# A change to a kernel

A Trainium2 kernel in Tile for eight cores. Each change is traced through the code before it is run; then its result is given, and at the end why.

## The inputs

From the reference program:

~~~python
kernel_name = 'mk_perceiver_d1_seqx_r4_73dd31'
~~~

The reference program's inputs, by name, type and shape, before any split over the cores:

~~~text
x: bfloat16 [1, 128, 512]
ctx_2048: bfloat16 [1, 12544, 512]
mask_BxS2_ff1: bfloat16 [1, 12544]
L0_xattn_Wq: bfloat16 [512, 512]
L0_xattn_bq: bfloat16 [512]
L0_xattn_Wk: bfloat16 [512, 512]
L0_xattn_bk: bfloat16 [512]
L0_xattn_Wv: bfloat16 [512, 512]
L0_xattn_bv: bfloat16 [512]
L0_xattn_Wqf: bfloat16 [64, 32]
L0_xattn_Wkf: bfloat16 [64, 32]
L0_xattn_Wo: bfloat16 [512, 512]
L0_xattn_bo: bfloat16 [512]
L0_attn_w_qkv: bfloat16 [1536, 512]
L0_attn_w_swiglu: bfloat16 [4096, 512]
L0_attn_w_out: bfloat16 [512, 2048]
L0_ffn_w_router: bfloat16 [2, 512]
L0_ffn_w_fc: bfloat16 [2, 2048, 512]
L0_ffn_w_proj: bfloat16 [2, 512, 2048]
~~~

## The kernel

This version passes the check below. Lines that stand in the diff are not repeated here, as marked.

~~~python
# ... lines 1 to 3 stand in the diff
AF = mybir.ActivationFunctionType
OP = mybir.AluOpType
BF = mybir.dt.bfloat16
F32 = mybir.dt.float32
# ... lines 8 to 16 stand in the diff
    return {
        "x": (None, CORES, None),
        "ctx_2048": (None, CORES, None),
        "mask_BxS2_ff1": (None, CORES),
        "L0_xattn_Wq": (CORES, None),
        "L0_xattn_bq": (CORES,),
        "L0_xattn_bv": (CORES,),
        "L0_attn_w_out": (None, CORES),
        "L0_ffn_w_fc": (None, CORES, None),
        "L0_ffn_w_proj": (None, None, CORES),
    }
def kernel(tc, ins, outs):
    nc = tc.nc
    x_in = ins["x"][0]
    ctx = ins["ctx_2048"][0]
    mask = ins["mask_BxS2_ff1"]
    pid = nc.sync.partition_id()
    with (
        tc.sbuf_pool(name="sb", bufs=1) as sb,
# ... lines 36 to 41 stand in the diff
        idb = sb.tile([128, 128], BF, name="idb")
        make_identity(nc, idb[:])
        idf = sb.tile([128, 128], F32, name="idf")
        make_identity(nc, idf[:])
        ones = sb.tile([128, 128], BF, name="ones")
        nc.gpsimd.memset(ones[:], 1.0 / 512.0)
        tri = sb.tile([128, 128], BF, name="tri")
        make_upper_triangular(nc, tri[:], 1.0, True)
        kvs = sb.tile([128, 8, 66], BF, name="kvs")
        nc.gpsimd.memset(kvs[:], 0.0)
        def const_col(val, name):
            t = sb.tile([128, 1], F32, name=name)
            nc.gpsimd.memset(t[:], val)
            return t
# ... lines 56 to 64 stand in the diff
        def blocks_T(dst, X):
            nc.vector.transpose(
# ... lines 67 to 115 stand in the diff
        wout_n = sb.tile([128, 4, 256], BF, name="wout_n")
        nc.sync.dma_start(out=wout_n[:], in_=ins["L0_attn_w_out"][:, :].rearrange("(m p) h -> p m h", p=128))
# ... lines 118 to 308 stand in the diff
        oT = sb.tile([64, 128], BF, name="oT")
# ... lines 310 to 324 stand in the diff
        ss = sb.tile([128, 2], F32, name="ss")
        junk = sb.tile([128, 2, 64], F32, name="junk")
        for s in range(2):
# ... lines 328 to 366 stand in the diff
            for hc in range(2):
                for k in range(4):
# ... lines 369 to 414 stand in the diff
        for e in range(2):
            for hc in range(2):
# ... lines 417 to 436 stand in the diff
        for e in range(2):
            for hc in range(2):
                nc.tensor.matmul(pp[e][:], aT[:, e, hc], pjT[:, e, hc], start=(hc == 0), stop=(hc == 1))
        f0 = sb.tile([128, 512], F32, name="f0")
        nc.scalar.activation(f0[:], pp[0][:], AF.Copy, scale=gt[:, 0:1])
        fs = sb.tile([128, 512], BF, name="fs")
# ... lines 443 to 453 stand in the diff
        nc.scalar.copy(ob[:, 256:512], pout[:, 256:512])
        oa = sb.tile([128, 512], BF, name="oa")
        exchange(oa[:], ob[:], repeat="R t f -> S (R t) f")
        nc.sync.dma_start(out=outs[0][0], in_=oa[:])
~~~

## The check

Each version is built for the chip and then run in the instruction-level simulator with its race detector on. The run must end, and the outputs must be finite and agree with the reference within bounds. A version can fail by a data race, a semaphore race, a deadlock, NaN or inf, wrong values, a read of memory that it has not written, or a refusal by the build. The simulator fills memory that was never written with NaN and refuses most reads of bytes that still belong to an earlier tile. Tile gives a tile its slot at its first write; tiles of one tag take their slots in the order in which the code first writes them, while other ready work may be reordered; a deadlock over slots is found when the kernel is built.

## Change 1, to the kernel above

~~~diff
--- before.py
+++ after.py
@@ -1,3 +1,4 @@
+from contextlib import ExitStack
 import concourse.bass as bass
 from concourse import mybir
 from concourse.masks import make_identity, make_upper_triangular
@@ -8,9 +9,7 @@
 GROUPS = [list(range(8))]
 CORES = ("core_a", "core_b", "hbm")
 NTOK = 1568
-SB = 256
-NSB = 6
-REM = 32
+UNITS = (128, 256, 256, 32, 256, 256, 256, 128)
 EPS_LN = 1e-5
 EPS_RMS = 1.1920929e-07
 def input_shard_spec():
@@ -36,6 +35,7 @@
         tc.psum_pool(name="ps", bufs=1) as ps,
         nc.allow_non_contiguous_dma(reason="small vectors"),
         nc.allow_low_precision(reason="zeros and ones"),
+        ExitStack() as stack,
     ):
         def bank(tag, shape, dt=F32):
             return ps.tile(shape, dt, tag=tag, name=tag)
@@ -56,9 +56,11 @@
         eps_ln = const_col(EPS_LN, "eps_ln")
         eps_lr = const_col(EPS_RMS * EPS_LN, "eps_lr")
         eps_rm = const_col(EPS_RMS, "eps_rm")
-        def load_blocks(dst, src):
+        eps_y = const_col(1e-6, "eps_y")
+        def load_blocks(dst, src, engines=None):
             for i in range(4):
-                nc.sync.dma_start(
+                eng = nc.sync if engines is None else engines[i % len(engines)]
+                eng.dma_start(
                     out=dst[32 * i:32 * i + 32],
                     in_=src[:, 128 * i:128 * i + 128].rearrange("(j b) e -> b j e", b=32),
                 )
@@ -67,49 +69,79 @@
                 dst.rearrange("p c (j b) -> p j c b", b=32),
                 X.rearrange("p j (a c) -> p j c a", c=4),
             )
-        xg = []
-        def load_ctx(s):
-            X = sb.tile([128, SB // 32, 128], BF, name=f"xg{s}")
-            load_blocks(X, ctx[s * SB:(s + 1) * SB])
-            xg.append(X)
-        load_ctx(0)
+        def col4(ap, c):
+            return ap.rearrange("p (j c) -> p c j", c=4)[:, c]
+        starts = [sum(UNITS[:u]) for u in range(len(UNITS))]
+        xg = [sb.tile([128, n // 32, 128], BF, name=f"xg{u}") for u, n in enumerate(UNITS)]
+        ct = [sb.tile([128, 4, n], BF, name=f"ct{u}") for u, n in enumerate(UNITS)]
+        def load_ctx(u, engines=None):
+            load_blocks(xg[u], ctx[starts[u]:starts[u] + UNITS[u]], engines)
         wk_n = sb.tile([128, 4, 512], BF, name="wk_n")
-        for m in range(4):
-            nc.sync.dma_start(out=wk_n[:, m], in_=ins["L0_xattn_Wk"][128 * m:128 * m + 128])
+        def load_wk(eng, m):
+            eng.dma_start(out=wk_n[:, m], in_=ins["L0_xattn_Wk"][128 * m:128 * m + 128])
         wkf_n = sb.tile([64, 4, 32], BF, name="wkf_n")
-        nc.sync.dma_start(out=wkf_n[:, 0], in_=ins["L0_xattn_Wkf"][:, :])
         wqf_n = sb.tile([64, 2, 32], BF, name="wqf_n")
-        nc.sync.dma_start(out=wqf_n[:, 0], in_=ins["L0_xattn_Wqf"][:, :])
         rows = sb.tile([32, 128], BF, name="rows")
         nc.gpsimd.memset(rows[:], 0.0)
-        nc.sync.dma_start(out=rows[0:4, :], in_=ins["L0_xattn_bk"][:].rearrange("(m p) -> m p", p=128))
-        nc.sync.dma_start(out=rows[4:16, :], in_=mask[0, 0:1536].rearrange("(t p) -> t p", p=128))
-        nc.sync.dma_start(out=rows[16:17, 0:32], in_=mask[0:1, 1536:1568])
-        bo_c = sb.tile([128, 4], BF, name="bo_c")
-        nc.sync.dma_start(out=bo_c[:], in_=ins["L0_xattn_bo"][:].rearrange("(p c) -> p c", c=4))
-        wv_n = sb.tile([128, 4, 512], BF, name="wv_n")
-        for m in range(4):
-            nc.sync.dma_start(out=wv_n[:, m], in_=ins["L0_xattn_Wv"][128 * m:128 * m + 128])
-        load_ctx(1)
-        xrem = sb.tile([128, 1, 128], BF, name="xrem")
-        load_blocks(xrem, ctx[NSB * SB:NTOK])
+        nc.gpsimd.dma_start(out=wkf_n[:, 0], in_=ins["L0_xattn_Wkf"][:, :])
+        nc.gpsimd.dma_start(out=rows[0:4, :], in_=ins["L0_xattn_bk"][:].rearrange("(m p) -> m p", p=128))
+        tiles = []
+        for u, n in enumerate(UNITS):
+            for o in range(0, n, 128):
+                tiles.append((starts[u] + o, min(128, n)))
+        full_runs = []
+        for k, (t0, n) in enumerate(tiles):
+            if n == 128:
+                if full_runs and full_runs[-1][1] == k:
+                    full_runs[-1][1] = k + 1
+                else:
+                    full_runs.append([k, k + 1])
+            else:
+                krem = k
+                nc.gpsimd.dma_start(
+                    out=rows[4 + k:5 + k, :].rearrange("o (r a) -> o r a", r=4),
+                    in_=mask[0:1, t0:t0 + 32].rearrange("o (r a) -> o r a", r=1).to_broadcast([1, 4, 32]),
+                )
+        for k0, k1 in full_runs:
+            t0 = tiles[k0][0]
+            nc.gpsimd.dma_start(
+                out=rows[4 + k0:4 + k1, :],
+                in_=mask[0, t0:t0 + 128 * (k1 - k0)].rearrange("(t p) -> t p", p=128),
+            )
+        nc.gpsimd.dma_start(out=wqf_n[:, 0], in_=ins["L0_xattn_Wqf"][:, :])
         x_own = sb.tile([16, 512], BF, name="x_own")
-        nc.sync.dma_start(out=x_own[:], in_=x_in[:, :])
+        nc.gpsimd.dma_start(out=x_own[:], in_=x_in[:, :])
         bq_c = sb.tile([64, 1], BF, name="bq_c")
-        nc.sync.dma_start(out=bq_c[:], in_=ins["L0_xattn_bq"][:].rearrange("(p o) -> p o", o=1))
+        nc.gpsimd.dma_start(out=bq_c[:], in_=ins["L0_xattn_bq"][:].rearrange("(p o) -> p o", o=1))
         bv_b = sb.tile([128, 64], BF, name="bv_b")
-        nc.sync.dma_start(
+        nc.gpsimd.dma_start(
             out=bv_b[:], in_=ins["L0_xattn_bv"][:].rearrange("(o f) -> o f", o=1).to_broadcast([128, 64])
         )
+        bo_c = sb.tile([128, 4], BF, name="bo_c")
+        nc.gpsimd.dma_start(out=bo_c[:], in_=ins["L0_xattn_bo"][:].rearrange("(p c) -> p c", c=4))
+        rt_n = sb.tile([2, 512], BF, name="rt_n")
+        nc.gpsimd.dma_start(out=rt_n[:], in_=ins["L0_ffn_w_router"][:, :])
+        load_wk(nc.sync, 0)
+        load_ctx(0, (nc.scalar, nc.sync))
+        load_wk(nc.scalar, 1)
+        load_wk(nc.sync, 2)
+        load_wk(nc.scalar, 3)
+        wv_x = sb.tile([128, 16, 128], BF, name="wv_x")
+        load_blocks(wv_x, ins["L0_xattn_Wv"])
+        load_ctx(1)
+        load_ctx(2)
+        load_ctx(3)
         wq_x = sb.tile([128, 2, 128], BF, name="wq_x")
         load_blocks(wq_x, ins["L0_xattn_Wq"])
-        for s in range(2, NSB):
-            load_ctx(s)
+        load_ctx(4)
         wo_x = sb.tile([128, 16, 128], BF, name="wo_x")
         load_blocks(wo_x, ins["L0_xattn_Wo"])
+        load_ctx(5)
         qkv_x = sb.tile([128, 6, 128], BF, name="qkv_x")
         for t in range(3):
             load_blocks(qkv_x[:, 2 * t:2 * t + 2], ins["L0_attn_w_qkv"][bass.ds(pid * 64 + 512 * t, 64)])
+        load_ctx(6)
+        load_ctx(7)
         sw_x = sb.tile([128, 16, 128], BF, name="sw_x")
         for t in range(2):
             load_blocks(sw_x[:, 8 * t:8 * t + 8], ins["L0_attn_w_swiglu"][bass.ds(pid * 256 + 2048 * t, 256)])
@@ -118,191 +150,237 @@
         fc_x = sb.tile([128, 16, 128], BF, name="fc_x")
         for e in range(2):
             load_blocks(fc_x[:, 8 * e:8 * e + 8], ins["L0_ffn_w_fc"][e])
-        rt_n = sb.tile([2, 512], BF, name="rt_n")
-        nc.sync.dma_start(out=rt_n[:], in_=ins["L0_ffn_w_router"][:, :])
         pj_n = sb.tile([128, 2, 4, 256], BF, name="pj_n")
         for e in range(2):
             nc.sync.dma_start(
                 out=pj_n[:, e], in_=ins["L0_ffn_w_proj"][e].rearrange("(m p) h -> p m h", p=128)
             )
-        def pi_cols(ap, c):
-            return ap.rearrange("p (j c) -> p c j", c=4)[:, c]
-        wkT = sb.tile([128, 4, 512], BF, name="wkT")
-        wvT = sb.tile([128, 4, 512], BF, name="wvT")
-        ct = [sb.tile([128, 4, SB], BF, name=f"ct{s}") for s in range(NSB)]
-        ctr = sb.tile([128, 4, REM], BF, name="ctr")
-        blocks_T(ct[0], xg[0])
-        for m in range(2):
-            nc.vector.tensor_copy(wkf_n[:, 1 + m], wkf_n[:, 0])
-        nc.vector.tensor_copy(wkf_n[:, 3], wkf_n[:, 0])
-        nc.vector.tensor_copy(wqf_n[:, 1], wqf_n[:, 0])
-        tpi = 0
-        def proj_T(dst, nat, m, copy):
-            t = bank("tp", [128, 4, 128], BF)
-            for c in range(4):
-                nc.tensor.transpose(t[:, c], pi_cols(nat[:, m], c), idb[:])
-            copy(dst[:, :, 128 * m:128 * m + 128], t[:])
-        for m in range(4):
-            proj_T(wkT, wk_n, m, nc.scalar.copy if m % 2 == 0 else nc.vector.tensor_copy)
-        t = bank("tp", [128, 4, 128], BF)
-        nc.tensor.transpose(t[:, 0, 0:64], wkf_n[:].rearrange("p r d -> p (r d)"), idb[0:64, 0:64])
-        nc.tensor.transpose(t[0:64, 1, 0:64], wqf_n[:].rearrange("p r d -> p (r d)"), idb[0:64, 0:64])
-        nc.tensor.transpose(t[:, 2, 0:32], rows[:], idb[0:32, 0:32])
-        wkfT = sb.tile([128, 64], BF, name="wkfT")
-        nc.vector.tensor_copy(wkfT[:], t[:, 0, 0:64])
-        wqfT = sb.tile([64, 64], BF, name="wqfT")
-        nc.vector.tensor_copy(wqfT[:], t[0:64, 1, 0:64])
-        cols = sb.tile([128, 32], F32, name="cols")
-        nc.vector.tensor_copy(cols[:], t[:, 2, 0:32])
-        for m in range(4):
-            proj_T(wvT, wv_n, m, nc.scalar.copy if m % 2 == 0 else nc.vector.tensor_copy)
-        va = sb.tile([128, 13, 16, 33], BF, name="va")
-        for k in range(13):
-            n = 128 if k < 12 else REM
-            nc.gpsimd.tensor_copy(va[0:n, k, :, 32], cols[0:n, 4 + k:5 + k].to_broadcast([n, 16]))
-        def norm_T(xT, name, scale, eps, residual=False):
-            xx = sb.tile([128, 4, 2, 16], BF, name=name + "_xx")
-            nc.vector.tensor_copy(xx[:, :, 0], xT)
-            nc.scalar.activation(xx[:, :, 1], xT, AF.Square)
-            st = bank("tp", [128, 2, 16])
-            for c in range(4):
-                nc.tensor.matmul(st[:], ones[:], xx[:, c], start=(c == 0), stop=(c == 3))
-            mean = sb.tile([128, 16], F32, name=name + "_mean")
-            nc.vector.tensor_copy(mean[:], st[:, 0])
-            var = sb.tile([128, 16], F32, name=name + "_var")
-            nc.vector.tensor_tensor(var[:], mean[:], mean[:], OP.mult)
-            nc.vector.tensor_tensor(var[:], st[:, 1], var[:], OP.subtract)
-            var0 = sb.tile([128, 16], F32, name=name + "_var0")
-            nc.vector.tensor_scalar(var0[:], var[:], 0.0, None, OP.max)
-            xc = sb.tile([128, 4, 16], F32, name=name + "_xc")
-            nc.vector.tensor_tensor(xc[:], xT, mean[:].rearrange("p (o t) -> p o t", o=1).to_broadcast([128, 4, 16]), OP.subtract)
-            nc.scalar.activation(var[:], var0[:], AF.Ln, scale=scale, bias=eps[:])
-            nc.scalar.activation(var[:], var[:], AF.Exp, scale=-0.5)
-            xn = sb.tile([128, 4, 16], BF, name=name + "_xn")
-            nc.vector.tensor_tensor(xn[:], xc[:], var[:].rearrange("p (o t) -> p o t", o=1).to_broadcast([128, 4, 16]), OP.mult)
-            if not residual:
-                return xn
-            v2 = sb.tile([128, 16], F32, name=name + "_v2")
-            nc.scalar.activation(v2[:], var0[:], AF.Ln, bias=eps_ln[:])
-            nc.scalar.activation(v2[:], v2[:], AF.Exp, scale=-0.5)
-            xr = sb.tile([128, 4, 16], F32, name=name + "_xr")
-            nc.gpsimd.tensor_tensor(xr[:], xc[:], v2[:].rearrange("p (o t) -> p o t", o=1).to_broadcast([128, 4, 16]), OP.mult)
-            nc.gpsimd.tensor_tensor(xr[:], xr[:], xT, OP.add)
-            return xn, xr
         def exchange(dst, src, **pattern):
             with tc.collective(replica_groups=GROUPS, shared_outs=[dst], sems=1) as cc:
                 (recv,) = cc.sems
                 inc = cc.remote_dma_broadcast_einops(dst, src, remote_sem=recv, **pattern)
                 cc.wait_inc(recv, inc, acquire=[dst])
-        kt = [sb.tile([128, 4, SB], BF, name=f"kt{s}") for s in range(2)]
+        def bc4(ap):
+            return ap.rearrange("p (o t) -> p o t", o=1).to_broadcast([128, 4, 16])
+        stack.enter_context(tc.manual_schedule(engines={
+            mybir.EngineType.PE, mybir.EngineType.Activation, mybir.EngineType.DVE}))
+        nc.scalar.preload_act_table_set("natural_log_exp_and_others")
+        wkT = sb.tile([128, 4, 512], BF, name="wkT")
+        wvT = sb.tile([128, 4, 512], BF, name="wvT")
+        wkfT = sb.tile([128, 64], BF, name="wkfT")
+        wqfT = sb.tile([64, 64], BF, name="wqfT")
+        cols = sb.tile([128, 32], F32, name="cols")
+        def proj_T(dst, nat, m, tag, copy):
+            t = bank(tag, [128, 4, 128], BF)
+            for c in range(4):
+                nc.tensor.transpose(t[:, c], col4(nat[:, m], c), idb[:])
+            copy(dst[:, :, 128 * m:128 * m + 128], t[:])
+        for m in range(3):
+            nc.vector.tensor_copy(wkf_n[:, 1 + m], wkf_n[:, 0])
+        proj_T(wkT, wk_n, 0, "kp0", nc.scalar.copy)
+        blocks_T(ct[0], xg[0])
+        t = bank("tp", [128, 4, 128], BF)
+        nc.tensor.transpose(t[:, 0, 0:64], wkf_n[:].rearrange("p r d -> p (r d)"), idb[0:64, 0:64])
+        nc.tensor.transpose(t[:, 2, 0:32], rows[:], idb[0:32, 0:32])
+        nc.vector.tensor_copy(cols[:], t[:, 2, 0:32])
+        proj_T(wkT, wk_n, 1, "kp1", nc.scalar.copy)
+        proj_T(wkT, wk_n, 2, "kp2", nc.vector.tensor_copy)
+        nc.vector.tensor_copy(wkfT[:], t[:, 0, 0:64])
+        proj_T(wkT, wk_n, 3, "kp3", nc.scalar.copy)
+        va = sb.tile([128, len(tiles), 16, 33], BF, name="va")
+        nc.gpsimd.memset(va[32:128, krem, :, 32], 0.0)
+        for k, (t0, n) in enumerate(tiles):
+            nc.gpsimd.tensor_copy(va[0:n, k, :, 32], cols[0:n, 4 + k:5 + k].to_broadcast([n, 16]))
+        kt = [sb.tile([128, 4, 256], BF, name=f"kt{s}") for s in range(2)]
         kp = [sb.tile([128, 2, 16, 64], BF, name=f"kp{s}") for s in range(2)]
         kvp = bank("kv", [128, 8, 33])
         state = {"first": True}
-        def emit_K(s, half, ctT, n, ktT):
-            p = bank("kt", [128, 2, SB])
+        def emit_K(u, half):
+            n, ktT = UNITS[u], kt[u % 2]
+            p = bank("kt", [128, 2, 256])
             for mm in range(2):
                 m = 2 * half + mm
                 for c in range(4):
-                    nc.tensor.matmul(p[:, mm, :n], wkT[:, c, 128 * m:128 * m + 128], ctT[:, c, :n],
+                    nc.tensor.matmul(p[:, mm, :n], wkT[:, c, 128 * m:128 * m + 128], ct[u][:, c, :n],
                                      start=(c == 0), stop=(c == 3))
             for mm in range(2):
                 m = 2 * half + mm
-                nc.scalar.activation(ktT[:, m, :n], p[:, mm, :n], AF.Identity, bias=cols[:, m:m + 1])
-        def emit_V(k, ctT, off, n):
+                if n == 32:
+                    nc.scalar.activation(
+                        ktT[:, m, 0:128].rearrange("p (r a) -> p r a", r=4),
+                        p[:, mm, 0:32].rearrange("p (r a) -> p r a", r=1).to_broadcast([128, 4, 32]),
+                        AF.Identity, bias=cols[:, m:m + 1])
+                else:
+                    nc.scalar.activation(ktT[:, m, :n], p[:, mm, :n], AF.Identity, bias=cols[:, m:m + 1])
+        def emit_V(u, i):
+            n = UNITS[u]
+            k = tiles.index((starts[u] + 128 * i, min(128, n)))
             p = bank("v", [128, 512])
             for c in range(4):
-                nc.tensor.matmul(p[:n], ctT[:, c, off:off + n], wvT[:, c], start=(c == 0), stop=(c == 3))
-            nc.vector.tensor_scalar(va[0:n, k, :, 0:32], p[:n].rearrange("p (h d) -> p h d", d=32),
-                                    cols[0:n, 4 + k:5 + k], None, OP.mult)
-        def emit_kp(ktT, kpT, nt, n):
+                if n == 32:
+                    nc.tensor.matmul(p[32 * c:32 * c + 32], ct[u][:, c, 0:32], wvT[:, c], start=True, stop=True)
+                else:
+                    nc.tensor.matmul(p[:], ct[u][:, c, 128 * i:128 * i + 128], wvT[:, c], start=(c == 0), stop=(c == 3))
+            nc.vector.tensor_scalar(va[:, k, :, 0:32], p[:].rearrange("p (h d) -> p h d", d=32),
+                                    cols[:, 4 + k:5 + k], None, OP.mult)
+        def emit_kp(u, split):
+            nt = max(1, UNITS[u] // 128)
+            ktT, kpT = kt[u % 2], kp[u % 2]
             pb = [bank(f"kp{i}", [128, 2, 4, 64]) for i in range(4)]
             for t in range(nt):
                 for m in range(4):
                     for i in range(4):
-                        nc.tensor.matmul(pb[i][:n, t, m], ktT[32 * i:32 * i + 32, m, 128 * t:128 * t + n],
+                        nc.tensor.matmul(pb[i][:, t, m], ktT[32 * i:32 * i + 32, m, 128 * t:128 * t + 128],
                                          wkfT[32 * i:32 * i + 32, :], start=True, stop=True)
             for i in range(4):
-                o = kpT[:n].rearrange("p t (m i) f -> p t m i f", i=4)[:, 0:nt, :, i]
-                nc.scalar.activation(o, pb[i][:n, 0:nt], AF.Relu)
-        def emit_kv(kpT, nt, n, k0, last):
+                o = kpT[:].rearrange("p t (m i) f -> p t m i f", i=4)[:, 0:nt, :, i]
+                if split and i % 2:
+                    nc.vector.tensor_scalar(o, pb[i][:, 0:nt], 0.0, None, OP.max)
+                else:
+                    nc.scalar.activation(o, pb[i][:, 0:nt], AF.Relu)
+        def emit_kv(u):
+            nt, kpT = max(1, UNITS[u] // 128), kp[u % 2]
             for t in range(nt):
+                k = tiles.index((starts[u] + 128 * t, min(128, UNITS[u])))
                 for h in range(16):
                     r, odd = h // 2, h % 2
-                    fin = last and t == nt - 1
-                    nc.tensor.matmul(kvp[64 * odd:64 * odd + 64, r], kpT[:n, t, h], va[0:n, k0 + t, h],
-                                     start=state["first"] and r == 0, stop=fin,
+                    nc.tensor.matmul(kvp[64 * odd:64 * odd + 64, r], kpT[:, t, h], va[:, k, h],
+                                     start=state["first"] and r == 0, stop=u == len(UNITS) - 1,
                                      skip_group_check=True)
                 state["first"] = False
-        units = [(ct[s], SB, 2, 128, 2 * s) for s in range(NSB)]
-        units.insert(2, (ctr, REM, 1, REM, 12))
-        src = [xg[s] for s in range(NSB)]
-        src.insert(2, xrem)
-        prev = None
-        with tc.manual_schedule(engines={mybir.EngineType.PE}):
-            for u, (ctT, n, nt, tn, k0) in enumerate(units):
-                if u + 1 < len(units):
-                    blocks_T(units[u + 1][0], src[u + 1])
-                ktT, kpT = kt[u % 2], kp[u % 2]
-                emit_K(u, 0, ctT, n, ktT)
-                emit_V(k0, ctT, 0, tn)
-                emit_K(u, 1, ctT, n, ktT)
-                if prev is not None:
-                    emit_kv(*prev, False)
-                emit_kp(ktT, kpT, nt, tn)
-                if nt == 2:
-                    emit_V(k0 + 1, ctT, 128, tn)
-                prev = (kpT, nt, tn, k0)
-            emit_kv(*prev, True)
-        t = bank("tp", [128, 4, 16], BF)
-        for c in range(4):
-            nc.tensor.transpose(t[:, c], pi_cols(x_own[:], c), idb[0:16, 0:16])
         xT = sb.tile([128, 4, 16], F32, name="xT")
-        nc.vector.tensor_copy(xT[:], t[:])
-        xn0 = norm_T(xT[:], "n0", 1.0, eps_ln)
+        xb = sb.tile([128, 4, 16], F32, name="xb")
+        def norm_a(xT, name):
+            x16 = sb.tile([128, 4, 16], BF, name=name + "_x16")
+            nc.vector.tensor_copy(x16[:], xT)
+            return x16
+        def norm_b(xT, x16, name):
+            st = bank("tp", [128, 16])
+            for c in range(4):
+                nc.tensor.matmul(st[:], ones[:], x16[:, c], start=(c == 0), stop=(c == 3))
+            xc = sb.tile([128, 4, 16], F32, name=name + "_xc")
+            nc.vector.tensor_tensor(xc[:], xT, bc4(st[:]), OP.subtract)
+            xq = sb.tile([128, 4, 16], BF, name=name + "_xq")
+            nc.scalar.activation(xq[:], xc[:], AF.Square)
+            return xc, xq
+        def norm_c(xc, xq, name, scale, eps, residual=None):
+            vr = bank("tp", [128, 16])
+            for c in range(4):
+                nc.tensor.matmul(vr[:], ones[:], xq[:, c], start=(c == 0), stop=(c == 3))
+            rs = sb.tile([128, 16], F32, name=name + "_rs")
+            nc.scalar.activation(rs[:], vr[:], AF.Ln, scale=scale, bias=eps[:])
+            nc.scalar.activation(rs[:], rs[:], AF.Exp, scale=-0.5)
+            xn = sb.tile([128, 4, 16], BF, name=name + "_xn")
+            nc.vector.tensor_tensor(xn[:], xc[:], bc4(rs[:]), OP.mult)
+            if residual is None:
+                return xn
+            v2 = sb.tile([128, 16], F32, name=name + "_v2")
+            nc.scalar.activation(v2[:], vr[:], AF.Ln, bias=eps_ln[:])
+            nc.scalar.activation(v2[:], v2[:], AF.Exp, scale=-0.5)
+            xr = sb.tile([128, 4, 16], F32, name=name + "_xr")
+            nc.gpsimd.tensor_tensor(xr[:], xc[:], bc4(v2[:]), OP.mult)
+            nc.gpsimd.tensor_tensor(xr[:], xr[:], residual, OP.add)
+            return xn, xr
+        wqT = sb.tile([128, 4, 64], BF, name="wqT")
+        woT = sb.tile([128, 4, 512], BF, name="woT")
+        qkvT = sb.tile([128, 4, 192], BF, name="qkvT")
+        swT = sb.tile([128, 4, 512], BF, name="swT")
+        fcT = sb.tile([128, 4, 512], BF, name="fcT")
         xn0a = sb.tile([128, 4, 128], BF, name="xn0a")
-        exchange(xn0a[:], xn0[:], repeat="R p c t -> S p c (R t)")
-        xb = sb.tile([128, 4, 16], F32, name="xb")
-        nc.vector.tensor_tensor(xb[:], xT[:], bo_c[:].rearrange("p (c o) -> p c o", o=1).to_broadcast([128, 4, 16]), OP.add)
-        wqT = sb.tile([128, 4, 64], BF, name="wqT")
-        blocks_T(wqT, wq_x)
         bqf = sb.tile([64, 1], F32, name="bqf")
-        nc.vector.tensor_copy(bqf[:], bq_c[:])
         bvf = sb.tile([128, 2, 32], F32, name="bvf")
-        nc.vector.tensor_copy(bvf[:].rearrange("p a b -> p (a b)"), bv_b[:])
-        pq = bank("tp", [64, 128])
-        for c in range(4):
-            nc.tensor.matmul(pq[:], wqT[:, c], xn0a[:, c], start=(c == 0), stop=(c == 3))
         qT = sb.tile([64, 128], BF, name="qT")
-        nc.scalar.activation(qT[:], pq[:], AF.Identity, bias=bqf[:])
-        pqf = bank("tp", [128, 128])
         qpT = sb.tile([128, 128], BF, name="qpT")
-        for h in range(2):
-            nc.tensor.matmul(pqf[64 * h:64 * h + 64], wqfT[32 * h:32 * h + 32], qT[32 * h:32 * h + 32], start=True, stop=True)
-        nc.scalar.activation(qpT[:], pqf[:], AF.Relu)
-        woT = sb.tile([128, 4, 512], BF, name="woT")
-        blocks_T(woT, wo_x)
-        qkvT = sb.tile([128, 4, 192], BF, name="qkvT")
-        blocks_T(qkvT, qkv_x)
-        swT = sb.tile([128, 4, 512], BF, name="swT")
-        blocks_T(swT, sw_x)
-        fcT = sb.tile([128, 4, 512], BF, name="fcT")
-        blocks_T(fcT, fc_x)
+        sel = sb.tile([128, 16], BF, name="sel")
+        q = {}
+        def task_x():
+            nc.vector.tensor_copy(wqf_n[:, 1], wqf_n[:, 0])
+            t = bank("tp", [128, 4, 64], BF)
+            for c in range(4):
+                nc.tensor.transpose(t[:, c, 0:16], col4(x_own[:], c), idb[0:16, 0:16])
+            nc.vector.tensor_copy(xT[:], t[:, :, 0:16])
+            nc.vector.tensor_copy(bqf[:], bq_c[:])
+            nc.vector.tensor_copy(bvf[:].rearrange("p a b -> p (a b)"), bv_b[:])
+            nc.vector.tensor_tensor(xb[:], xT[:], bo_c[:].rearrange("p (c o) -> p c o", o=1).to_broadcast([128, 4, 16]), OP.add)
+            q["x16"] = norm_a(xT[:], "n0")
+            nc.vector.tensor_reduce(sel[:], idb[:].rearrange("p (r t) -> p t r", t=16), mybir.AxisListType.X, OP.add)
+        def task_n1():
+            q["xc"] = norm_b(xT[:], q["x16"], "n0")
+        def task_n2():
+            xn0 = norm_c(*q["xc"], "n0", 1.0, eps_ln)
+            exchange(xn0a[:], xn0[:], repeat="R p c t -> S p c (R t)")
+            t = bank("tp", [64, 64], BF)
+            nc.tensor.transpose(t[:], wqf_n[:].rearrange("p r d -> p (r d)"), idb[0:64, 0:64])
+            nc.vector.tensor_copy(wqfT[:], t[:])
+        def task_q():
+            pq = bank("tp", [64, 128])
+            for c in range(4):
+                nc.tensor.matmul(pq[:], wqT[:, c], xn0a[:, c], start=(c == 0), stop=(c == 3))
+            nc.scalar.activation(qT[:], pq[:], AF.Identity, bias=bqf[:])
+        def task_qf():
+            pqf = bank("tp", [128, 128])
+            for h in range(2):
+                nc.tensor.matmul(pqf[64 * h:64 * h + 64], wqfT[32 * h:32 * h + 32], qT[32 * h:32 * h + 32], start=True, stop=True)
+            nc.scalar.activation(qpT[:], pqf[:], AF.Relu)
+        side = {
+            1: [task_x],
+            2: [task_n1, lambda: blocks_T(wqT, wq_x)],
+            3: [task_n2],
+            4: [lambda: blocks_T(woT[:, :, 0:256], wo_x[:, 0:8]), lambda: blocks_T(woT[:, :, 256:512], wo_x[:, 8:16]), task_q],
+            5: [lambda: blocks_T(qkvT, qkv_x), lambda: nc.gpsimd.tensor_scalar(qkvT[:, :, 0:64], qkvT[:, :, 0:64], -1.0, None, OP.mult), task_qf],
+            6: [lambda: blocks_T(swT[:, :, 0:256], sw_x[:, 0:8]), lambda: blocks_T(swT[:, :, 256:512], sw_x[:, 8:16])],
+        }
+        last = len(UNITS) - 1
+        for u, n in enumerate(UNITS):
+            emit_K(u, 0)
+            if u == 0:
+                blocks_T(wvT[:, :, 0:256], wv_x[:, 0:8])
+                blocks_T(wvT[:, :, 256:512], wv_x[:, 8:16])
+                emit_K(u, 1)
+                emit_V(u, 0)
+                blocks_T(ct[1], xg[1])
+                emit_kp(u, False)
+                continue
+            emit_V(u, 0)
+            if u < last:
+                blocks_T(ct[u + 1], xg[u + 1])
+            emit_K(u, 1)
+            emit_kv(u - 1)
+            emit_kp(u, u == last)
+            if n == 256:
+                emit_V(u, 1)
+            for task in side.get(u, ()):
+                task()
+        emit_kv(last)
         nc.vector.tensor_copy(kvs[0:64, :, 0:33], kvp[0:64])
         nc.scalar.copy(kvs[64:128, :, 33:66], kvp[64:128])
         kvr = sb.tile([128, 8, 66], BF, name="kvr")
         exchange(kvr[:], kvs[:], rearrange="R p S f -> S p R f")
+        woutT = sb.tile([128, 2, 512], BF, name="woutT")
+        pjT = sb.tile([128, 2, 2, 512], BF, name="pjT")
+        rtT = sb.tile([128, 4, 2], BF, name="rtT")
+        def fill_T(dst, blk, tag, copy):
+            t = bank(tag, [128, 4, 128], BF)
+            for m in range(4):
+                nc.tensor.transpose(t[:, m], blk(m), idb[:])
+            copy(dst.rearrange("p (m o) -> p m o", m=4), t[:])
+        fill_T(woutT[:, 0], lambda m: wout_n[:, m, 0:128], "kp0", lambda o, i: nc.vector.tensor_scalar(o, i, 0.5, None, OP.mult))
+        fill_T(woutT[:, 1], lambda m: wout_n[:, m, 128:256], "kp1", lambda o, i: nc.scalar.mul(o, i, 0.5))
+        t = bank("kp2", [128, 4, 2], BF)
+        for c in range(4):
+            nc.tensor.transpose(t[:, c], col4(rt_n[:], c), idb[0:2, 0:2])
+        nc.vector.tensor_copy(rtT[:, :, 1:2], t[:, :, 1:2])
+        nc.vector.tensor_scalar(rtT[:, :, 0:1], t[:, :, 0:1], -1.0, None, OP.mult)
         po = bank("kt", [128, 2, 33])
         for r in range(8):
             nc.tensor.matmul(po[:], qpT[:], kvr[:, r], start=(r == 0), stop=(r == 7))
-        den = sb.tile([128, 2, 1], F32, name="den")
-        nc.vector.tensor_copy(den[:], po[:, :, 32:33])
         rin = sb.tile([128, 2, 1], F32, name="rin")
-        nc.vector.tensor_scalar(rin[:], den[:], 1e-8, None, OP.add)
+        o1 = sb.tile([128, 2, 32], F32, name="o1")
+        o2 = sb.tile([128, 2, 32], BF, name="o2")
+        nc.vector.tensor_scalar(rin[:], po[:, :, 32:33], 1e-8, None, OP.add)
+        for h in range(2):
+            nc.vector.scalar_tensor_tensor(o1[:, h], bvf[:, h], po[:, h, 32:33], po[:, h, 0:32], OP.mult, OP.add)
         nc.vector.reciprocal(rin[:], rin[:])
-        o1 = sb.tile([128, 2, 32], F32, name="o1")
-        nc.vector.tensor_tensor(o1[:], bvf[:], den[:].to_broadcast([128, 2, 32]), OP.mult)
-        nc.vector.tensor_tensor(o1[:], po[:, :, 0:32], o1[:], OP.add)
-        o2 = sb.tile([128, 2, 32], BF, name="o2")
         nc.vector.tensor_tensor(o2[:], o1[:], rin[:].to_broadcast([128, 2, 32]), OP.mult)
         pt = bank("v", [64, 128], BF)
         nc.tensor.transpose(pt[:], o2[:].rearrange("p a b -> p (a b)"), idb[:])
@@ -310,15 +388,25 @@
         nc.vector.tensor_copy(oT[:], pt[:])
         oTr = sb.tile([128, 4, 16], BF, name="oTr")
         exchange(oTr[:], oT[:], rearrange="R (p c) (S t) -> S (R p) c t", sizes={"c": 4, "p": 16, "t": 16})
+        for hc in range(2):
+            fill_T(pjT[:, 0, hc], lambda m: pj_n[:, 0, m, 128 * hc:128 * hc + 128], f"kp{hc}",
+                   nc.vector.tensor_copy if hc else nc.scalar.copy)
+        blocks_T(fcT[:, :, 0:128], fc_x[:, 0:4])
         py = bank("kt", [128, 4, 16])
         for m in range(4):
             for k in range(4):
-                nc.tensor.matmul(py[:, m], pi_cols(woT[:, k], m), oTr[:, k], start=(k == 0), stop=(k == 3))
+                nc.tensor.matmul(py[:, m], col4(woT[:, k], m), oTr[:, k], start=(k == 0), stop=(k == 3))
+        x16 = sb.tile([128, 4, 16], BF, name="x16")
+        nc.vector.tensor_tensor(x16[:], py[:], xb[:], OP.add)
         x1 = sb.tile([128, 4, 16], F32, name="x1")
         nc.vector.tensor_tensor(x1[:], py[:], xb[:], OP.add)
-        xn1, xr1 = norm_T(x1[:], "n1", 1.0 + EPS_RMS, eps_lr, True)
+        xc, xq = norm_b(x1[:], x16, "n1")
+        xn1, xr1 = norm_c(xc, xq, "n1", 1.0 + EPS_RMS, eps_lr, x1[:])
         xn1a = sb.tile([128, 4, 128], BF, name="xn1a")
         exchange(xn1a[:], xn1[:], repeat="R p c t -> S p c (R t)")
+        for hc in range(2):
+            fill_T(pjT[:, 1, hc], lambda m: pj_n[:, 1, m, 128 * hc:128 * hc + 128], f"kp{hc}",
+                   nc.vector.tensor_copy if hc else nc.scalar.copy)
         pqkv = bank("v", [128, 3, 64])
         for c in range(4):
             nc.tensor.matmul(pqkv[:].rearrange("p s d -> p (s d)"), xn1a[:, c], qkvT[:, c], start=(c == 0), stop=(c == 3))
@@ -328,39 +416,32 @@
             nc.scalar.activation(junk[:, s], pqkv[:, s], AF.Square, accum_out=ss[:, s:s + 1])
         ssa = sb.tile([128, 8, 2], F32, name="ssa")
         exchange(ssa[:], ss[:], repeat="R p f -> S p R f")
+        blocks_T(fcT[:, :, 128:256], fc_x[:, 4:8])
         rq = sb.tile([128, 2], F32, name="rq")
         nc.vector.tensor_reduce(rq[:], ssa[:].rearrange("p r s -> p s r"), mybir.AxisListType.X, OP.add)
         nc.scalar.activation(rq[:], rq[:], AF.Ln, scale=1.0 / 512.0, bias=eps_rm[:])
         nc.scalar.activation(rq[:], rq[:], AF.Exp, scale=-0.5)
-        nrq = sb.tile([128, 1], F32, name="nrq")
-        nc.vector.tensor_scalar(nrq[:], rq[:, 0:1], -1.0, None, OP.mult)
-        wf = sb.tile([128, 64], F32, name="wf")
-        nc.scalar.activation(wf[:], pqkv[:, 1], AF.Exp, scale=rq[:, 1:2])
         wb = sb.tile([128, 2, 64], BF, name="wb")
-        nc.vector.tensor_copy(wb[:, 1], wf[:])
-        nc.vector.tensor_tensor(wb[:, 0], pqkv[:, 2], wf[:], OP.mult)
+        nc.scalar.activation(wb[:, 1], pqkv[:, 1], AF.Exp, scale=rq[:, 1:2])
+        nc.vector.tensor_tensor(wb[:, 0], pqkv[:, 2], wb[:, 1], OP.mult)
         eq = sb.tile([128, 64], F32, name="eq")
-        nc.scalar.activation(eq[:], pqkv[:, 0], AF.Exp, scale=nrq[:])
-        pe_ = bank("tp", [64, 128])
-        nc.tensor.transpose(pe_[:], eq[:], idf[:])
+        nc.scalar.activation(eq[:], pqkv[:, 0], AF.Exp, scale=rq[:, 0:1])
+        nc.scalar.activation(eq[:], eq[:], AF.Ln, bias=1.0)
         pc = bank("kt", [64, 2, 128])
         for s in (1, 0):
             nc.tensor.matmul(pc[:, s], wb[:, s], tri[:], start=True, stop=True)
-        eT = sb.tile([64, 128], F32, name="eT")
-        nc.vector.tensor_scalar(eT[:], pe_[:], 1.0, None, OP.add)
+        pe_ = bank("tp", [64, 128])
+        nc.tensor.transpose(pe_[:], eq[:], idf[:])
         dn = sb.tile([64, 128], F32, name="dn")
-        nc.vector.scalar_tensor_tensor(dn[:], pc[:, 1], 1e-6, eT[:], OP.add, OP.mult)
-        nc.vector.reciprocal(dn[:], dn[:])
+        nc.scalar.activation(dn[:], pc[:, 1], AF.Ln, bias=eps_y[0:64])
+        nc.vector.tensor_tensor(dn[:], pe_[:], dn[:], OP.add)
+        nc.scalar.activation(dn[:], dn[:], AF.Exp, scale=-1.0)
         yT = sb.tile([64, 128], BF, name="yT")
         nc.vector.tensor_tensor(yT[:], pc[:, 0], dn[:], OP.mult)
         yTa = sb.tile([128, 4, 128], BF, name="yTa")
         exchange(yTa[:], yT[:], repeat="R (p c) t -> S (R p) c t", sizes={"c": 4, "p": 16})
-        woutT = sb.tile([128, 2, 512], BF, name="woutT")
-        for hc in range(2):
-            t = bank("tp", [128, 4, 128], BF)
-            for m in range(4):
-                nc.tensor.transpose(t[:, m], wout_n[:, m, 128 * hc:128 * hc + 128], idb[:])
-            nc.vector.tensor_copy(woutT[:, hc].rearrange("p (m o) -> p m o", m=4), t[:])
+        nc.scalar.preload_act_table(AF.Tanh)
+        blocks_T(fcT[:, :, 256:384], fc_x[:, 8:12])
         pg = bank("kp0", [128, 2, 128])
         pu = bank("kp1", [128, 2, 128])
         for s, pp in ((1, pg), (0, pu)):
@@ -369,46 +450,39 @@
                     nc.tensor.matmul(pp[:, hc], swT[:, k, 256 * s + 128 * hc:256 * s + 128 * hc + 128], yTa[:, k],
                                      start=(k == 0), stop=(k == 3))
         ge = sb.tile([128, 2, 128], F32, name="ge")
-        nc.scalar.activation(ge[:], pg[:], AF.Exp, scale=-1.0)
-        nc.vector.tensor_scalar(ge[:], ge[:], 1.0, None, OP.add)
-        nc.vector.reciprocal(ge[:], ge[:])
+        nc.scalar.activation(ge[:], pg[:], AF.Tanh, scale=0.5)
+        nc.scalar.preload_act_table_set("natural_log_exp_and_others")
         gs = sb.tile([128, 2, 128], F32, name="gs")
-        nc.vector.tensor_tensor(gs[:], pg[:], ge[:], OP.mult)
+        nc.vector.scalar_tensor_tensor(gs[:], ge[:], 1.0, pg[:], OP.add, OP.mult)
         hT = sb.tile([128, 2, 128], BF, name="hT")
         nc.vector.tensor_tensor(hT[:], pu[:], gs[:], OP.mult)
         pz = bank("kp2", [128, 4, 128])
         for m in range(4):
             for hc in range(2):
-                nc.tensor.matmul(pz[:, m], pi_cols(woutT[:, hc], m), hT[:, hc], start=(hc == 0), stop=(hc == 1))
+                nc.tensor.matmul(pz[:, m], col4(woutT[:, hc], m), hT[:, hc], start=(hc == 0), stop=(hc == 1))
         zs = sb.tile([128, 8, 4, 16], BF, name="zs")
-        nc.vector.tensor_copy(zs[:].rearrange("p s m t -> p m s t")[:, 0:2], pz[:, 0:2].rearrange("p m (s t) -> p m s t", t=16))
-        nc.scalar.copy(zs[:].rearrange("p s m t -> p m s t")[:, 2:4], pz[:, 2:4].rearrange("p m (s t) -> p m s t", t=16))
+        zv = zs[:].rearrange("p s m t -> p m s t")
+        nc.vector.tensor_copy(zv[:, 0:2], pz[:, 0:2].rearrange("p m (s t) -> p m s t", t=16))
+        nc.scalar.copy(zv[:, 2:4], pz[:, 2:4].rearrange("p m (s t) -> p m s t", t=16))
         zr = sb.tile([128, 8, 64], BF, name="zr")
         exchange(zr[:], zs[:].rearrange("p s m t -> p s (m t)"), rearrange="R p S f -> S p R f")
+        blocks_T(fcT[:, :, 384:512], fc_x[:, 12:16])
         pzs = bank("kt", [128, 4, 16])
         for r in range(8):
             nc.tensor.matmul(pzs[:].rearrange("p c t -> p (c t)"), idb[:], zr[:, r], start=(r == 0), stop=(r == 7))
+        x26 = sb.tile([128, 4, 16], BF, name="x26")
+        nc.vector.tensor_tensor(x26[:], pzs[:], xr1[:], OP.add)
         x2 = sb.tile([128, 4, 16], F32, name="x2")
         nc.vector.tensor_tensor(x2[:], pzs[:], xr1[:], OP.add)
-        xn2 = norm_T(x2[:], "n2", 1.0, eps_ln)
+        xc, xq = norm_b(x2[:], x26, "n2")
+        xn2 = norm_c(xc, xq, "n2", 1.0, eps_ln)
         xn2a = sb.tile([128, 4, 128], BF, name="xn2a")
         exchange(xn2a[:], xn2[:], repeat="R p c t -> S p c (R t)")
-        rtT = sb.tile([128, 4, 2], BF, name="rtT")
-        t = bank("tp", [128, 4, 2], BF)
+        pout = bank("v", [16, 512])
         for c in range(4):
-            nc.tensor.transpose(t[:, c], pi_cols(rt_n[:], c), idb[0:2, 0:2])
-        nc.vector.tensor_copy(rtT[:], t[:])
-        pjT = sb.tile([128, 2, 2, 512], BF, name="pjT")
-        for e in range(2):
-            for hc in range(2):
-                t = bank("tp", [128, 4, 128], BF)
-                for m in range(4):
-                    nc.tensor.transpose(t[:, m], pj_n[:, e, m, 128 * hc:128 * hc + 128], idb[:])
-                (nc.vector.tensor_copy if hc else nc.scalar.copy)(pjT[:, e, hc].rearrange("p (m o) -> p m o", m=4), t[:])
+            nc.tensor.matmul(col4(pout[:], c), x2[:, c], idf[:], start=(c == 0), stop=False, skip_group_check=True)
         pf = [bank("kp0", [128, 2, 128]), bank("kp1", [128, 2, 128])]
-        prt = bank("v", [128, 2])
-        for c in range(4):
-            nc.tensor.matmul(prt[:], xn2a[:, c], rtT[:, c], start=(c == 0), stop=(c == 3))
+        prt = bank("tp", [128, 1])
         aT = sb.tile([128, 2, 2, 128], BF, name="aT")
         lT = sb.tile([128, 2, 2, 128], BF, name="lT")
         lw = sb.tile([128, 2, 2, 128], BF, name="lw")
@@ -417,20 +491,21 @@
                 for k in range(4):
                     nc.tensor.matmul(pf[e][:, hc], fcT[:, k, 256 * e + 128 * hc:256 * e + 128 * hc + 128], xn2a[:, k],
                                      start=(k == 0), stop=(k == 3))
+            if e == 0:
+                for c in range(4):
+                    for s in range(2):
+                        nc.tensor.matmul(prt[:], xn2a[:, c], rtT[:, c, s:s + 1], start=(c + s == 0), stop=(c + s == 4))
             nc.scalar.activation(lT[:, e], pf[e][:], AF.Square)
             nc.vector.tensor_scalar(lw[:, e], pf[e][:], 0.0, 0.25, OP.is_ge, OP.max)
             nc.vector.tensor_tensor(aT[:, e], lT[:, e], lw[:, e], OP.mult)
-        lg = sb.tile([128, 2], F32, name="lg")
-        nc.vector.tensor_copy(lg[:], prt[:])
         dl = sb.tile([128, 1], F32, name="dl")
-        nc.vector.tensor_tensor(dl[:], lg[:, 1:2], lg[:, 0:1], OP.subtract)
         ad = sb.tile([128, 1], F32, name="ad")
-        nc.vector.tensor_scalar(ad[:], dl[:], -1.0, None, OP.mult)
-        nc.vector.tensor_tensor(ad[:], ad[:], dl[:], OP.max)
+        gt = sb.tile([128, 2], F32, name="gt")
+        nc.vector.tensor_copy(dl[:], prt[:])
+        nc.scalar.activation(ad[:], dl[:], AF.Abs)
         nc.scalar.activation(ad[:], ad[:], AF.Exp, scale=-1.0)
         nc.vector.tensor_scalar(ad[:], ad[:], 1.0, None, OP.add)
         nc.vector.reciprocal(ad[:], ad[:])
-        gt = sb.tile([128, 2], F32, name="gt")
         nc.vector.tensor_scalar(gt[:, 0:1], dl[:], 0.0, ad[:], OP.is_le, OP.mult)
         nc.vector.tensor_scalar(gt[:, 1:2], dl[:], 0.0, ad[:], OP.is_gt, OP.mult)
         pp = [bank("kp2", [128, 512]), bank("kp3", [128, 512])]
@@ -443,11 +518,6 @@
         nc.vector.scalar_tensor_tensor(fs[:], pp[1][:], gt[:, 1:2], f0[:], OP.mult, OP.add)
         fr = sb.tile([128, 512], BF, name="fr")
         exchange(fr[:], fs[:], rearrange="R (S t) f -> S (R t) f")
-        sel = sb.tile([128, 16], BF, name="sel")
-        nc.vector.tensor_reduce(sel[:], idb[:].rearrange("p (r t) -> p t r", t=16), mybir.AxisListType.X, OP.add)
-        pout = bank("kt", [16, 512])
-        for c in range(4):
-            nc.tensor.matmul(pi_cols(pout[:], c), x2[:, c], idf[:], start=(c == 0), stop=False, skip_group_check=True)
         nc.tensor.matmul(pout[:], sel[:], fr[:], start=False, stop=True, skip_group_check=True)
         ob = sb.tile([16, 512], BF, name="ob")
         nc.vector.tensor_copy(ob[:, 0:256], pout[:, 0:256])
~~~

### Trace

1. Hunks in order.
- Imports and constants: `UNITS` replaces SB/NSB/REM.
- `with` list: `ExitStack() as stack`.
- `eps_y`; `load_blocks` gains `engines`.
- Loads: tiles `xg`, `ct` per unit; small loads move to gpsimd; wk and unit 0 are split over scalar and sync; `wv_x` replaces `wv_n`; mask rows are regrouped.
- Main loop: `manual_schedule` for PE, Activation, DVE; remainder unit replicated four times; V remainder in four partition groups; norms split; side tasks.
- Tail: `woutT`, `pjT`, `rtT` built early; gate by Tanh; division by Ln/Exp; router logit as one column; `pout` moves from tag "kt" to "v".

2. Unit arithmetic. 128+256+256+32+256+256+256+128 = 1568 = NTOK. `starts` = 0, 128, 384, 640, 672, 928, 1184, 1440. `tiles` has 1+2+2+1+2+2+2+1 = 13 entries; `krem` = 5 at t0 = 640. `full_runs` = [0,5] and [6,13]. The second reads mask 672 to 672+896 = 1568, into rows 10 to 16 of 32. Row 9 gets 32 mask values repeated four times. The gpsimd memset of `rows` covers the rest before the transpose. No row is missed.

3. Remainder unit, u=3. Does replication count tokens four times? `emit_K` writes `ktT[:, m, 0:128]` as four copies of 32 columns, so kp rows 32c+a are equal for c=0..3. `emit_V` writes `p[32 * c:32 * c + 32]` with the contraction part c only, so the four groups of V add to the full V inside `emit_kv`. Column 32 is the normalizer: `memset(va[32:128, krem, :, 32], 0.0)` and then only `va[0:32]` gets the mask. It counts once. All 128 partitions of `va[:, 5, h]` are written before `emit_kv(3)`.

4. Legality of those operands. The four V matmuls start outputs at 0, 32, 64, 96; the Trainium skill's TensorE page admits these column starts. Each has start=True in its own quadrant, so no clear harms another. The memset starts at partition 32 and covers 96 partitions on GpSimd in SBUF. Could the builder refuse that span? The Trainium skill does not say that a 96-partition span from 32 is illegal; it remains the least certain operand.

5. Layouts. `load_blocks` plus `blocks_T` gives dst[p, c, o] = W[o, 4p+c]; `col4` with a PE transpose gives the same. `wvT` through `blocks_T` halves (j 0..7, 8..15) therefore matches `ct`. `fcT` in four pieces covers columns 0..511, `woT` two halves, `swT` two halves.

6. Loop trips. u=0: K half 0, wvT, K half 1, V(0), `ct[1]`, kp(0), `continue`. u=1: V, `ct[2]`, K half 1, kv(0), kp(1), V second tile as n=256. u=7: n=128, no next `ct`, kv(6), kp split between ACT and DVE on different banks, then `emit_kv(7)`. `state["first"]` gives start=True to h=0 and h=1 only, partitions 0-63 and 64-127 of the "kv" bank; other columns find clear bits and overwrite. `stop` on unit 7 has one tile per head. kt and kp alternate by u%2; kp(u-1) is consumed by kv(u-1) before kp(u+1) rewrites it.

7. Slots. Tags tp, kp0..3, kt, v, kv are eight banks, none over 2 KiB. Is there a cycle under program order on three engines? The first `tp` tile is held until `wkfT` is copied, and its next user is in `task_x`, later. kp0..3 hold the weight transposes, each copied in the text before `emit_kp(0)`. In each norm, `st` is read by `xc` before `vr` is written. `pqkv` ("v") has its last read at `eq`; `pout` comes after. `pe_`, `prt` follow consumed `tp` tiles. Each release precedes the next first write in the text on all three engines, so no cycle forms.

8. Exchanges inside the ordered region. `task_q` at u=4 waits on `xn0a`, sent in `task_n2` at u=3. The send needs `xn0`, computed earlier in the order. Every core runs the same order, so no core waits on something it must first pass. Late DMA loads have their own tiles and wait on no computation.

9. Late names. `wqf_n[:, 1]` is filled in `task_x`, transposed in `task_n2`, and `wqfT` read in `task_qf`. `bqf`, `bvf`, `xb`, `sel` come from `task_x`. Lambdas in `fill_T` are called at once, so `hc` is current. `q["xc"]` unpacks to xc, xq.

10. Attention output. `scalar_tensor_tensor(o1[:, h], bvf[:, h], po[:, h, 32:33], po[:, h, 0:32], ...)` has one PSUM tensor plus a pointer scalar, which the Trainium skill's PSUM page does not count. The value is bv*den + num, as before.

11. Signs. The q part of `qkvT` is multiplied by -1 on GpSimd in SBUF; the square is unchanged; `eq` = exp(-q r). Ln with bias 1.0, added to Ln(pc+1e-6), then Exp of the negative: 1/((1+e)(den+1e-6)), the old quotient. The add has only `pe_` in PSUM as tensor input.

12. Gate. (tanh(g/2)+1)*g is twice silu; `woutT` carries 0.5. Exact factor. Tanh has its table preload, and the ln/exp set is reloaded after it on the ordered ACT queue.

13. Router. `rtT` column 0 is negated; eight matmuls sum to logit1 - logit0, start at c+s=0 once, stop at c=3, s=1 once. `Abs` then replaces max(dl, -dl).

14. `pout` on "v": c=0 clears the bank, c=1..3 overwrite disjoint strided columns, and the `sel` matmul adds. No other tile uses "v" in between. The norms compute variance from centred values, which is no less accurate. The `sel` reduce remains under `allow_low_precision`.

15. Weighing. No fault is established on the printed lines. The riskiest new access is the remainder V and its mask column; `nc.gpsimd.memset(va[32:128, krem, :, 32], 0.0)` closes its value and initialization. The residual doubt is a build refusal of that span or of a preload, then a scheduling problem in the unseen builder. The forecast is a pass.

Verdict before the run: it passes the check (chance of passing: 70 in 100).

### Result

The version was refused by the build.

~~~text
AssertionError: Memset output 0 (va_294) accesses 96 partitions starting at partition 32; an SBUF/PSUM operand of a non-DMA instruction must start at partition 0 (up to 128 partitions), 64 (up to 64) or 32 or 96 (up to 32)
~~~

## Trying a fix

The message names output 0 of a memset, `va_294`, with 96 partitions from partition 32. The change added that instruction: `nc.gpsimd.memset(va[32:128, krem, :, 32], 0.0)` spans 128 - 32 = 96. An operand of a non-DMA instruction starting at 32 may cover at most 32 partitions. Steps 4 and 15 doubted this span but left it unresolved. The repair must zero the mask column on partitions 32 to 127 through a legal operand, with the 32 mask values ending on partitions 0 to 31. One memset over all 128 partitions does so, because the following `tensor_copy` at `krem` has `n` = 32 and overwrites `va[0:32]`. The other printed partition slices fit: the V and `wkfT` slices take 32 each, and `kvs[64:128]` takes 64.

~~~diff
--- before.py
+++ after.py
@@ -189,5 +189,5 @@
         proj_T(wkT, wk_n, 3, "kp3", nc.scalar.copy)
         va = sb.tile([128, len(tiles), 16, 33], BF, name="va")
-        nc.gpsimd.memset(va[32:128, krem, :, 32], 0.0)
+        nc.gpsimd.memset(va[:, krem, :, 32], 0.0)
         for k, (t0, n) in enumerate(tiles):
             nc.gpsimd.tensor_copy(va[0:n, k, :, 32], cols[0:n, 4 + k:5 + k].to_broadcast([n, 16]))
~~~

The memset now starts at partition 0 and covers 128, which the message allows. The new overlap on partitions 0 to 31 is between two Pool instructions that both start at partition 0, and Tile tracks the pair. No space is added. The build stopped early, so a later refusal, such as a table preload or `bias=1.0`, or a scheduling fault may still be hidden; a pass remains likelier. Chance of passing: 82 in 100.

The patched version passed the check.

The run confirms that the refusal is gone and that the patched version builds, ends and agrees with the reference in the simulator; it was not run on a chip. The patch cures the fault for the check. Every part of the change stays. Its cost is 32 more partitions in the clear, whose mask values the copy at `krem` then overwrites, so that copy must follow the memset. No other printed place needs mending.

## Why change 1 failed

The deciding rule comes from the builder's message: the start partition of a non-DMA operand limits how many partitions it may cover, so a slice can lie inside its tile and still be refused.

Before the change no such slice arose. For the mask column the remainder used only `va[0:n, k, :, 32]` with n = 32, and `emit_kv` read only `va[0:n, k0 + t, h]`, so partitions 32 to 127 of that tile needed no zeros.

On a chip. The build refuses this version, so no program exists and nothing reaches a chip.

The trace in hindsight. Step 4 went wrong. It asked "Could the builder refuse that span?" and took the lack of a known ban as enough to go on. Step 15 rightly kept "a build refusal of that span" as a residual doubt, but it forecast a pass without settling it, and its sentence "No fault is established on the printed lines" missed the fault in the memset that it quotes.

The printed slice already gives start 32 and length 96. The column starts cited in step 4 concern matmul outputs of 32 partitions and say nothing of a span of 96. The neighbouring operands had fitting shapes: `p[32 * c:32 * c + 32]` spans 32, and `kvp[64 * odd:64 * odd + 64, r]` spans 64.

Step 7 holds: the patched version was built and passed, so no deadlock over slots was found. No second fault showed.

To carry over. When a change adds a compute instruction on a partition slice that starts above 0, work out start and length and test them against the builder's limits: 128 from 0, 64 from 64, 32 from 32 or 96.
